# A change to a kernel

A Trainium2 kernel in Tile. Each change is traced through the code before it is run; then its result is given, and at the end why.

## The inputs

From the reference program:

~~~python
kernel_name = 'mk_xattn_ffn_d4_seqx_r8_9a5f14'
~~~

The reference program's inputs, by name, type and shape:

~~~text
x: float32 [32, 64, 256]
ctx_2048: float32 [32, 64, 256]
L0_xattn_gamma: float32 []
L0_ffn_gate_w: float32 [704, 256]
L0_ffn_up_w: float32 [704, 256]
L0_ffn_down_w: float32 [256, 704]
L0_ffn_gate_s: float32 [704]
L0_ffn_up_s: float32 [704]
L0_ffn_down_s: float32 [256]
L1_xattn_Wq: float32 [256, 256]
L1_xattn_bq: float32 [256]
L1_xattn_Wkv: float32 [256, 512]
L1_xattn_bkv: float32 [512]
L1_xattn_Wp: float32 [256, 256]
L1_xattn_bp: float32 [256]
L1_ffn_wq: float32 [256, 2048]
L1_ffn_bq: float32 [2048]
L1_ffn_wk: float32 [256, 2048]
L1_ffn_bk: float32 [2048]
L1_ffn_wv: float32 [256, 2048]
L1_ffn_bv: float32 [2048]
L1_ffn_wo: float32 [2048, 256]
L1_ffn_bo: float32 [256]
L1_ffn_ln1_w: float32 [256]
L1_ffn_ln1_b: float32 [256]
L1_ffn_ln2_w: float32 [256]
L1_ffn_ln2_b: float32 [256]
L1_ffn_w_gate: float32 [256, 4]
L1_ffn_we1: float32 [4, 256, 256]
L1_ffn_be1: float32 [4, 256]
L1_ffn_we2: float32 [4, 256, 256]
L1_ffn_be2: float32 [4, 256]
L2_xattn_w_in: float32 [192, 64]
L2_xattn_b_in: float32 [192]
L2_xattn_w_out: float32 [64, 64]
L2_xattn_b_out: float32 [64]
L2_xattn_w_ct: float32 [64, 64]
L2_xattn_b_ct: float32 [64]
L2_ffn_w1: float32 [1024, 256]
L2_ffn_g1: float32 [256]
L2_ffn_w2: float32 [1024, 256]
L2_ffn_g2: float32 [256]
L2_ffn_w3: float32 [256, 1024]
L2_ffn_g3: float32 [1024]
L3_ffn_gate_w: float32 [8, 256]
L3_ffn_w_gate: float32 [8, 256, 176]
L3_ffn_w_up: float32 [8, 256, 176]
L3_ffn_w_down: float32 [8, 176, 256]
L3_ffn_sw_gate: float32 [256, 352]
L3_ffn_sw_up: float32 [256, 352]
L3_ffn_sw_down: float32 [352, 256]
~~~

## The kernel

This version passes the check below. Parts that the changes do not touch are left out, as marked.

~~~python
from contextlib import ExitStack
import numpy as np
import concourse.bass as bass
import concourse.tile as tile
from concourse import mybir
from concourse._compat import with_exitstack
F32 = mybir.dt.float32
BF = mybir.dt.bfloat16
I16 = mybir.dt.int16
AF = mybir.ActivationFunctionType
ALU = mybir.AluOpType
AX = mybir.AxisListType
PSUM = bass.MemoryType.PSUM
P = 128
T = 2048
D = 256
NT = T // P
NG = 4
RND = 1.5 * 2.0**23
NEG = -1.0e30
# ... lines 21 to 23 left out
def tile_net(ctx: ExitStack, tc: tile.TileContext, a: dict, out: bass.AP):
    nc = tc.nc
    V, S, G, PE = nc.vector, nc.scalar, nc.gpsimd, nc.tensor
    def bc(ap, axis, shape):
        return ap.unsqueeze(axis).to_broadcast(shape)
    const = ctx.enter_context(tc.tile_pool(name="const", bufs=1, side="left"))
# ... lines 30 to 39 left out
    xs = [const.tile([P, D], F32, name=f"x{i}") for i in range(NT)]
    cs = [const.tile([P, D], F32, name=f"c{i}") for i in range(NT)]
    def fetch(i):
        nc.sync.dma_start(xs[i], a["x"][i * P : (i + 1) * P, :])
        nc.sync.dma_start(cs[i], a["ctx_2048"][i * P : (i + 1) * P, :])
    AHEAD = 5
    for i in range(AHEAD if STAGES[0] == "A" else NT):
        fetch(i)
    pending = []
    def ln_stats(pool, srcs):
        n = len(srcs)
        mv = pool.tile([P, n, 2], F32, name="mv")
        for j, src in enumerate(srcs):
            st = pool.tile([P, 6], F32, name="bnst")
            V.bn_stats(st, src)
            V.bn_aggr(mv[:, j, :], st)
        ve = pool.tile([P, n], F32, name="ve")
        V.tensor_scalar(ve, mv[:, :, 1], 1e-5, None, ALU.add)
        rstd = pool.tile([P, n], F32, name="rstd")
        G.tensor_tensor(rstd, ve, mhalf[:, :n], ALU.pow)
        return mv, rstd
    def ln_apply(dst, src, mv, rstd, j):
        V.tensor_scalar(dst, src, mv[:, j, 0:1], rstd[:, j : j + 1], ALU.subtract, ALU.mult)
    def transpose_to(psum, src, tag, name):
        tp = psum.tile([P, 2, P], F32, tag=tag, name=name)
        for c in range(2):
            PE.transpose(tp[:, c, :], src[:, c * P : (c + 1) * P], ident)
        return tp
    def bcast_row(pool, src, n, name):
        t = pool.tile([P, n], F32, name=name)
        nc.sync.dma_start(t, src.partition_broadcast(P) if len(src.shape) == 1 else src.to_broadcast([P, n]))
        return t
    def load(pool, shape, src, name, eng=None):
        t = pool.tile(shape, F32, name=name)
        (eng or nc.sync).dma_start(t, src)
# ... lines 75 to 87 left out
            masks.append(s)
            vals.append(m)
            if k == 0:
                cur = pool.tile([P, n, e], F32, name="t2p")
                V.scalar_tensor_tensor(cur, s, -4.0, p, ALU.mult, ALU.add)
        return masks, vals
    def softmax_small(pool, logits, n, e):
        m = pool.tile([P, n], F32, name="smm")
        V.tensor_reduce(m, logits, AX.X, ALU.max)
        d = pool.tile([P, n, e], F32, name="smd")
        V.tensor_tensor(d, logits, bc(m, 2, [P, n, e]), ALU.subtract)
        S.activation(d, d, AF.Exp)
        s = pool.tile([P, n], F32, name="sms")
        V.tensor_reduce(s, d, AX.X, ALU.add)
        V.reciprocal(s, s)
        p = pool.tile([P, n, e], F32, name="smp")
        V.tensor_tensor(p, d, bc(s, 2, [P, n, e]), ALU.mult)
        return p
    def attention_constants(pool):
        k = {}
        sel3 = pool.tile([P, 16, P], BF, name="sel3")
        G.memset(sel3[0:96], 1.0)
        G.memset(sel3[96:P], 0.0)
        for t in range(3):
            G.affine_select(
                sel3[32 * t : 32 * t + 32], sel3[32 * t : 32 * t + 32], [[-1, 16], [0, P]], ALU.is_equal, 0.0,
                base=0, channel_multiplier=1,
            )
        k["sel3"] = sel3
        k["vmo"], k["nm3"] = [], []
        for b in range(2):
            vmo = pool.tile([P, 2, 4, 160], F32, name=f"vmo{b}")
            V.memset(vmo, 0.0)
            for lc in range(2):
                for q in range(4):
                    o = 32 * q + (8 * q + 16) % 32
                    V.memset(vmo[:, lc, :, o : o + 8], 1.0)
            k["vmo"].append(vmo)
            nm3 = pool.tile([P, D], BF, name=f"nm3{b}")
            V.memset(nm3, 0.0)
            k["nm3"].append(nm3)
        k["st"] = []
        for b in range(4):
            pair = {}
            for kind in "qk":
                pair[kind] = pool.tile([P, 16, D], BF, name=f"st{kind}{b}")
                (V if kind == "q" else G).memset(pair[kind][64:P], 0.0)
            k["st"].append(pair)
        i3 = ident.rearrange("p (c m) -> p c m", m=32)
        k["shift"], k["mask"] = [], []
        for r in range(2):
            sh = pool.tile([P, 4, 32], F32, name=f"shift{r}")
            G.memset(sh, 0.0)
            G.tensor_copy(sh[:, :, 16 * r : 16 * r + 16], i3[:, :, 16 - 16 * r : 32 - 16 * r])
            k["shift"].append(sh.rearrange("p c m -> p (c m)"))
        for r in range(2):
            m = pool.tile([P, 1], F32, name=f"mask{r}")
            V.tensor_reduce(m, k["shift"][1 - r], AX.X, ALU.add)
            k["mask"].append(m)
        return k
    def values_of(vmo, lc):
        return vmo[:, lc].rearrange("p c (q z) -> p c q z", z=40)[:, :, :, 0:8]
# ... lines 150 to 162 stand in the diff
        st = k["st"][i % 4][kind]
        for a_ in range(3):
            for b_ in range(3):
# ... lines 166 to 172 stand in the diff
        qr = banded(band)
        negm = pool.tile([P, 2, 16], F32, name="negm")
        for qc in range(2):
            lo, hi = qr[qc]
            for hp in range(8):
                sc = psum.tile([P, 2, D], F32, tag="s1", name=f"s1_{i}_{qc}_{hp}", bufs=2)
                if band is not None:
                    PE.matmul(
                        sc[:, :, lo:hi], identb, band[:, qc, :, lo:hi], start=True, stop=False, skip_group_check=True,
                    )
                for hh in range(2):
                    PE.matmul(
                        sc[:, hh, lo:hi], qs[:, 2 * hp + hh, qc * P : (qc + 1) * P], ks[:, 2 * hp + hh, lo:hi],
                        start=band is None, stop=True, skip_group_check=band is not None,
                    )
                V.tensor_reduce(negm[:, qc, 2 * hp : 2 * hp + 2], sc[:, :, lo:hi], AX.X, ALU.max, negate=True)
                yield
        tp = psum.tile([P, 2, P], F32, tag="tp", name=f"nmT_{i}")
        for qc in range(2):
# ... lines 192 to 200 stand in the diff
        G.tensor_tensor(nm3[64:80], r, t, ALU.subtract)
        nms[i] = nm3
        yield
    def attend_unit(pool, psum, k, qs, ks, nm3, band, scale, i, u):
        q, lc = divmod(u, 2)
        lo, hi = banded(band)[lc]
        sc = psum.tile([P, 4, D], F32, tag="s2", name=f"s2_{i}_{u}", bufs=2)
        for c in range(4):
# ... lines 209 to 214 stand in the diff
            if lc == 0:
                parts = [((0, 64), 64, 1, -1), ((64, 192), 64 - 64, -1, 1)]
            else:
                parts = [((64, 192), 64 - 128 + 64, 1, -1), ((192, 256), 64 + 128 - 192, -1, 1)]
            for (s0, s1), base, step, chan in parts:
                G.affine_select(
# ... lines 221 to 227 stand in the diff
        for c in range(4):
            PE.matmul(
                o[32 * c : 32 * c + 32, q // 2, lo:hi], vmo[:, lc, c, 32 * q : 32 * q + 32], e[:, c, lo:hi],
                start=u == 0, stop=q % 2 == 1 and lc == 1, skip_group_check=True,
            )
    def normalised(pool, psum, k, oc, i):
# ... lines 234 to 280 stand in the diff
    def run_A(w, side):
        with ExitStack() as es:
            cp = es.enter_context(tc.tile_pool(name="Ac", bufs=1, side=side))
            pool = es.enter_context(tc.tile_pool(name="Aw", bufs=2, side=side))
            dram = es.enter_context(tc.tile_pool(name="Ad", bufs=4, space=bass.MemoryType.DRAM))
            psum = es.enter_context(tc.tile_pool(name="Ap", bufs=1, space=PSUM))
            k = attention_constants(cp)
            st = {}
            def prepare(i):
                if i + AHEAD < NT:
# ... lines 291 to 314 stand in the diff
            w[nm] = load(wp, [P, 2, 704], a[f"L0_ffn_{nm}_w"].rearrange("(c p) n -> p c n", p=P), f"w{nm}")
            w[nm + "_s"] = load(wp, [P, 6], a[f"L0_ffn_{nm}_s"], f"s{nm}")
        dn = wp.tile([P, 6, D], F32, name="wdown")
        nc.sync.dma_start(dn[:, 0:5, :], a["L0_ffn_down_w"][0:640, :].rearrange("(c p) n -> p c n", p=P))
        nc.sync.dma_start(dn[0:64, 5, :], a["L0_ffn_down_w"][640:704, :])
        w["down"] = dn
        w["down_s"] = bcast_row(wp, a["L0_ffn_down_s"], D, "sdown")
        return w
    def run_B(w, side):
        with tc.tile_pool(name="Bw", bufs=2, side=side) as pool, tc.tile_pool(
            name="Bp", bufs=2, space=PSUM
        ) as psum:
            for g in range(NG):
                ids = range(4 * g, 4 * g + 4)
                xnT = norm_T(pool, psum, ids)
                hT = pool.tile([P, 6, 512], F32, name="hT")
                for ic in range(6):
                    m = P if ic < 5 else 64
                    gp = psum.tile([P, 512], F32, name="gp")
                    up = psum.tile([P, 512], F32, name="up")
                    for t, nm in ((gp, "gate"), (up, "up")):
                        for c in range(2):
                            PE.matmul(
                                t[:m], w[nm][:, c, ic * P : ic * P + m], xnT[:, c, :], start=c == 0, stop=c == 1
                            )
                    sg = pool.tile([P, 512], F32, name="sg")
                    S.activation(sg[:m], gp[:m], AF.Silu, scale=w["gate_s"][:m, ic : ic + 1])
                    V.scalar_tensor_tensor(
                        hT[:m, ic, :], up[:m], w["up_s"][:m, ic : ic + 1], sg[:m], ALU.mult, ALU.mult
                    )
                for j, i in enumerate(ids):
                    op = psum.tile([P, D], F32, name="op")
                    for ic in range(6):
                        m = P if ic < 5 else 64
                        PE.matmul(
                            op, hT[:m, ic, j * P : (j + 1) * P], w["down"][:m, ic, :], start=ic == 0, stop=ic == 5
                        )
                    t = pool.tile([P, D], F32, name="t")
                    V.tensor_tensor(t, op, w["down_s"], ALU.mult)
                    G.tensor_tensor(xs[i], xs[i], t, ALU.add)
    def norm_T(pool, psum, ids, src=None, wb=None, keep=None):
        src = xs if src is None else src
        mv, rstd = ln_stats(pool, [src[i] for i in ids])
        xnT = pool.tile([P, 2, 512], F32, name="xnT")
        for j, i in enumerate(ids):
            xn = pool.tile([P, D], F32, name="xn")
            ln_apply(xn, src[i], mv, rstd, j)
            if keep is not None:
                keep(i, xn)
            tp = transpose_to(psum, xn, "tp", f"xnT_{i}")
            dst = xnT[:, :, j * P : (j + 1) * P]
            if wb is None:
                S.copy(dst, tp)
            else:
                for c in range(2):
                    S.activation(
                        dst[:, c, :], tp[:, c, :], AF.Identity, bias=wb[1][:, c : c + 1], scale=wb[0][:, c : c + 1]
                    )
        return xnT
    def load_C(wp):
        w = {}
        w["q"] = load(wp, [P, 2, D], a["L1_xattn_Wq"].rearrange("(c p) n -> p c n", p=P), "wq")
# ... lines 377 to 386 left out
    def run_C(w, side):
        H, HD = 16, 16
        with ExitStack() as es:
            qkp = es.enter_context(tc.tile_pool(name="Cqk", bufs=1, side=side))
            kT = qkp.tile([P, 8, T], BF, name="kT")
            vz = qkp.tile([P, NT, 4, 4, 64], BF, name="vz")
# ... lines 393 to 397 left out
            S.mul(w["q"], w["q"], 0.25)
            S.mul(w["bq"], w["bq"], 0.25)
            def scales(pool, t, nm):
# ... lines 401 to 407 left out
                V.reciprocal(rs, s)
                return s, rs
            with tc.tile_pool(name="C1v", bufs=1, side=side) as vp, tc.tile_pool(
                name="C1w", bufs=3, side=side
            ) as pool, tc.tile_pool(name="C1p", bufs=2, space=PSUM) as psum:
                vall = vp.tile([P, NT, D], F32, name="vall")
                for i in range(NT):
                    tp = transpose_to(psum, cs[i], "tp", f"cT_{i}")
                    cT = pool.tile([P, 2, P], F32, name="cT")
                    S.copy(cT, tp)
# ... lines 418 to 430 left out
                    S.copy(kp[:, :, 0, :], k3)
                    G.tensor_tensor(k3, k3, kp[:, :, 0, :], ALU.subtract)
                    S.copy(kp[:, :, 1, :], k3)
# ... lines 434 to 455 left out
                V.reciprocal(rsv, svb)
# ... lines 457 to 463 left out
                for i in range(NT):
# ... lines 465 to 470 left out
            with tc.tile_pool(name="C2w", bufs=1, side=side) as pool, tc.tile_pool(
                name="C2s", bufs=2, side=side
            ) as small, tc.tile_pool(name="C2e", bufs=2, side=side) as ep, tc.tile_pool(
                name="C2p", bufs=1, space=PSUM
            ) as psum, tc.manual_schedule():
                sq, nsq, sums, av = {}, {}, {}, {}
                def queries(i):
                    mv, rstd = ln_stats(pool, [xs[i]])
                    yield
                    xn = pool.tile([P, D], F32, name="xn")
                    ln_apply(xn, xs[i], mv, rstd, 0)
                    yield
                    tp = transpose_to(psum, xn, "tp", f"xnT_{i}")
                    xnT = pool.tile([P, 2, P], F32, name="xnT")
                    S.copy(xnT, tp)
                    yield
                    qp_ = psum.tile([P, D], F32, tag="tp", name=f"qps_{i}")
                    for c in range(2):
                        PE.matmul(qp_, xnT[:, c, :], w["q"][:, c, :], start=c == 0, stop=c == 1)
                    yield
# ... lines 491 to 497 left out
                    yield
                    qi = pool.tile([P, H, 4, HD], BF, name="qi")
                    V.tensor_scalar(qi, bc(q3, 2, [P, H, 4, HD]), RND, RND, ALU.add, ALU.subtract)
                    yield
                    tb = psum.tile([P, 8, P], BF, tag="tp", name=f"qTp_{i}")
# ... lines 503 to 506 left out
                    yield
                    z = qz[i % 2].rearrange("p (a b) t -> p a b t", b=2)
                    for b in range(2):
                        S.copy(z[64 * b : 64 * b + 64, :, b, :], tb[64 * b : 64 * b + 64])
                        yield
                def output(i):
                    avs = pool.tile([P, 4, P], F32, name="avs")
                    S.copy(avs, av[i])
                    yield
                    rs = small.tile([P, H], F32, name="rs")
                    V.tensor_tensor(rs, sums[i][:, 0, :], sums[i][:, 1, :], ALU.add)
                    V.reciprocal(rs, rs)
                    yield
                    tp = psum.tile([P, P], F32, tag="tp", name=f"rsT_{i}")
                    PE.transpose(tp[0:H, :], rs, ident)
                    rsT = small.tile([H, P], F32, name="rsT")
                    S.copy(rsT, tp[0:H, :])
                    yield
                    rb = psum.tile([P, 4, P], F32, tag="tp", name=f"rb_{i}")
# ... lines 526 to 530 left out
                    yield
                    V.tensor_tensor(avs, avs, rb, ALU.mult)
                    yield
                    op = psum.tile([P, D], F32, tag="tp", name=f"op_{i}")
                    for q in range(4):
                        PE.matmul(op, avs[:, q, :], w["p"][:, q, :], start=q == 0, stop=q == 3)
                    yield
                    t = pool.tile([P, D], F32, name="t")
                    V.tensor_tensor(t, op, w["bp"], ALU.add)
                    G.tensor_tensor(xs[i], xs[i], t, ALU.add)
                    yield
                def scores(n, part):
                    i, h = divmod(n, H)
                    sc = psum.tile([P, 1024], F32, tag=f"sc{part}", name=f"sc{part}_{n}", bufs=2 - part)
# ... lines 545 to 551 left out
                def product(n, eT):
                    i, h = divmod(n, H)
                    if h == 0:
                        av[i] = psum.tile([P, 4, P], F32, name=f"av_{i}", tag="av", bufs=1)
                    for kt in range(NT):
                        r0 = 64 * (kt % 2)
                        PE.matmul(
                            av[i][r0 : r0 + 64, h // 4, :], vz[:, kt, h // 4, h % 4, :], eT[:, kt, :],
                            start=h == 0 and kt < 2, stop=h == H - 1 and kt >= NT - 2, skip_group_check=True,
                        )
                for _ in queries(0):
                    pass
                N = NT * H
# ... lines 565 to 567 left out
                qs = out_ = iter(())
                for n in range(N + LAG):
                    i, h = divmod(n, H)
                    if h == 0 and i + 1 < NT:
                        qs = queries(i + 1)
                    if n < N:
                        if h == 0:
                            sums[i] = small.tile([P, 2, H], F32, name="sums", bufs=3)
                        mx = ep.tile([P, 2], F32, name="mx")
                        e = ep.tile([P, 1024], F32, name="e")
                        a_, b_ = sca.pop(n), scb.pop(n)
                        V.tensor_reduce(mx[:, 0:1], a_, AX.X, ALU.max)
                        V.tensor_scalar(e, b_, 1.0, mx[:, 0:1], ALU.mult, ALU.max, accum_out=mx[:, 1:2])
                        nb = ep.tile([P, 1], F32, name="nb")
                        V.tensor_scalar(nb, mx[:, 1:2], nsq[i][:, h : h + 1], LN255, ALU.mult, ALU.add)
                        ei = ep.tile([P, T], I16, name="ei")
                        for part, src in ((0, a_), (1, e)):
                            S.activation(
                                ei[:, part * 1024 : part * 1024 + 1024], src, AF.Exp, bias=nb,
                                scale=sq[i][:, h : h + 1], accum_out=sums[i][:, part, h : h + 1],
# ... lines 588 to 591 left out
                    if n - 1 in eis:
                        eb = ep.tile([P, T], BF, name="eb", bufs=3)
                        G.tensor_copy(eb, eis.pop(n - 1))
                        eTs[n - 1] = ep.tile([P, NT, P], BF, name="eT", bufs=4)
                        nc.sync.dma_start_transpose(eTs[n - 1], eb)
                    if n >= LAG:
                        product(n - LAG, eTs.pop(n - LAG))
                        if (n - LAG) % H == H - 1:
                            out_ = output((n - LAG) // H)
                    next(out_, None)
                    if h in (0, 1, 2, 3, 5, 7, 9, 10, 11):
                        next(qs, None)
                for _ in out_:
                    pass
# ... lines 606 to 618 left out
    def run_D(w, side):
        with tc.tile_pool(name="Dh", bufs=1, side=side) as hpool:
# ... lines 621 to 624 left out
            hs = [hpool.tile([P, D], F32, name=f"h{i}") for i in range(NT)]
            run_D_attention(w, side, hs)
            run_D_moe(w, side, hs)
    def run_D_attention(w, side, hs):
        scale = 1.0 / float(np.sqrt(128.0))
        NU = 64
        with ExitStack() as es:
            tpool = es.enter_context(tc.tile_pool(name="Dt", bufs=1, side=side))
            wpool = es.enter_context(tc.tile_pool(name="Dws", bufs=2, side=side))
            pool = es.enter_context(tc.tile_pool(name="Dw", bufs=2, side=side))
            psum = es.enter_context(tc.tile_pool(name="Dp", bufs=1, space=PSUM))
# ... lines 636 to 638 left out
            def inputs(g):
                ids = range(4 * g, 4 * g + 4)
                mv, rstd = ln_stats(pool, [xs[i] for i in ids])
                for j, i in enumerate(ids):
                    ln_apply(hs[i], xs[i], mv, rstd, j)
                mv, rstd = ln_stats(pool, [hs[i] for i in ids])
                for j, i in enumerate(ids):
                    hn = pool.tile([P, D], F32, name="hn")
                    ln_apply(hn, hs[i], mv, rstd, j)
                    G.tensor_tensor(hs[i], hs[i], w["bo"], ALU.add)
                    tp = transpose_to(psum, hn, "tp", f"hnTp_{i}")
                    for c in range(2):
                        S.activation(
                            hnT[g][:, c, j * P : (j + 1) * P], tp[:, c, :], AF.Identity,
                            bias=w["ln1_b"][:, c : c + 1], scale=w["ln1_w"][:, c : c + 1],
# ... lines 654 to 664 left out
            def values(b, j):
                hg, g = divmod(b, NG)
                if j == 0:
                    vs[b] = pool.tile([P, 4, 512], F32, name="v", bufs=3)
                wv = weights_of(hg)[0]
                vp = psum.tile([P, 512], F32, tag="vy", name="vp", bufs=2)
                for c in range(2):
                    PE.matmul(vp, hnT[g][:, c, j * P : (j + 1) * P], wv[:, c, :], start=c == 0, stop=c == 1)
                S.copy(vs[b][:, j, :], vp)
            def projections(u):
                b, hh = divmod(u, 4)
                hg, g = divmod(b, NG)
                h = 4 * hg + hh
                _, wq, wk, _ = weights_of(hg)
                qks[u] = []
                for nm, wt, bias in (("q", wq, w["bq"]), ("k", wk, w["bk"])):
# ... lines 681 to 686 left out
                    for h0, h1 in ((0, 64), (64, 0)):
                        S.activation(
# ... lines 689 to 693 left out
            def scores(u):
                qr, kr = qks.pop(u)
# ... lines 696 to 700 left out
                mx = pool.tile([P, 4], F32, name="mx")
                V.tensor_reduce(mx, sp, AX.X, ALU.max)
                s = pool.tile([P, 4, P], F32, name="s", bufs=3)
                V.tensor_tensor(s, sp, bc(mx, 2, [P, 4, P]), ALU.subtract)
                S.activation(s, s, AF.Exp, scale=scale)
                sm = pool.tile([P, 4], F32, name="sm")
                V.tensor_reduce(sm, s, AX.X, ALU.add)
                V.reciprocal(sm, sm)
                V.tensor_tensor(s, s, bc(sm, 2, [P, 4, P]), ALU.mult)
                ss[u] = s
            def transposed(u):
                s = ss.pop(u)
                tp = psum.tile([P, 4, P], F32, tag="tp", name="sTp")
# ... lines 714 to 716 left out
                S.copy(pTs[u], tp)
            def product(u):
                b, hh = divmod(u, 4)
                h = 4 * (b // NG) + hh
                pT = pTs.pop(u)
# ... lines 722 to 729 left out
                S.activation(oTs[b][:, hh, :], op, AF.Identity, bias=w["bvT"][:, h : h + 1])
            def output(b, j):
                hg, g = divmod(b, NG)
# ... lines 733 to 740 left out
            for j in range(4):
                values(0, j)
            for u in range(NU + 8):
                b, hh = divmod(u, 4)
# ... lines 745 to 752 left out
                if u < NU:
# ... lines 754 to 756 left out
                    if b + 1 < NU // 4:
                        values(b + 1, hh)
    def run_D_moe(w, side, hs):
        with tc.tile_pool(name="DMw", bufs=2, side=side) as pool, tc.tile_pool(
            name="DMp", bufs=2, space=PSUM
        ) as psum:
            for g in range(NG):
                ids = range(4 * g, 4 * g + 4)
                hT = norm_T(pool, psum, ids, src=hs, wb=(w["ln2_w"], w["ln2_b"]))
                gp = psum.tile([P, 4, 4], F32, tag="tp", name="gpl")
                for j in range(4):
                    for c in range(2):
                        PE.matmul(
                            gp[:, j, :], hT[:, c, j * P : (j + 1) * P], w["gate"][:, c, :], start=c == 0, stop=c == 1
                        )
                raw = softmax_small(pool, gp, 4, 4)
                (s1, s2), (m1, m2) = top2(pool, raw, 4, 4)
                e2 = pool.tile([P, 4], F32, name="e2")
                V.tensor_tensor(e2, m2, m1, ALU.subtract)
                S.activation(e2, e2, AF.Exp)
                w1 = pool.tile([P, 4], F32, name="w1")
                V.tensor_scalar(w1, e2, 1.0, None, ALU.add)
                V.reciprocal(w1, w1)
                V.tensor_tensor(e2, e2, w1, ALU.mult)
                V.tensor_tensor(s1, s1, bc(w1, 2, [P, 4, 4]), ALU.mult)
                V.tensor_tensor(s2, s2, bc(e2, 2, [P, 4, 4]), ALU.mult)
                comb = pool.tile([P, 4, 4], F32, name="comb")
                V.tensor_tensor(comb, s1, s2, ALU.add)
                for e in range(4):
                    hm = pool.tile([P, 2, 512], F32, name="hm")
                    for ic in range(2):
                        hp_ = psum.tile([P, 512], F32, name="hmp")
                        for c in range(2):
                            PE.matmul(
                                hp_, w["we1"][:, c, e, ic * P : (ic + 1) * P], hT[:, c, :], start=c == 0, stop=c == 1
                            )
                        S.activation(hm[:, ic, :], hp_, AF.Gelu, bias=w["be1"][:, e, ic : ic + 1])
                    for j, i in enumerate(ids):
                        ep = psum.tile([P, D], F32, name="ep")
                        for ic in range(2):
                            PE.matmul(
                                ep, hm[:, ic, j * P : (j + 1) * P], w["we2"][:, e, ic, :], start=ic == 0, stop=False
                            )
                        PE.matmul(ep, ones[0:1, :], w["be2"][:, e, :], start=False, stop=True)
                        V.scalar_tensor_tensor(hs[i], ep, comb[:, j, e : e + 1], hs[i], ALU.mult, ALU.add)
                for i in ids:
                    G.tensor_tensor(xs[i], xs[i], hs[i], ALU.add)
    def load_E(wp):
        w = {}
        w["band"] = load(wp, [P, 2, D], a["c_band"], "band")
        for nm in ("b_in", "b_out", "b_ct"):
            w[nm] = load(wp, [P, 3 if nm == "b_in" else 1], a[f"L2_xattn_{nm}"], nm)
        w["bv"] = bcast_row(wp, a["L2_xattn_bv"], P, "ebv")
        bd = wp.tile([P, 5, P], F32, name="bd")
        G.memset(bd, 0.0)
        for h0 in (0, 64):
            rows = slice(h0, h0 + 64)
            nc.sync.dma_start(
                bd[rows, 0:3, h0 : h0 + 64], a["L2_xattn_w_in"].rearrange("i (t o) -> i t o", t=3)
            )
            nc.sync.dma_start(bd[rows, 3, h0 : h0 + 64], a["L2_xattn_w_out"])
            nc.sync.dma_start(bd[rows, 4, h0 : h0 + 64], a["L2_xattn_w_ct"])
        w["bd"] = bd
        return w
    def run_E(w, side):
        bd = w["bd"]
        with ExitStack() as es:
            cp = es.enter_context(tc.tile_pool(name="Ec", bufs=1, side=side))
            pool = es.enter_context(tc.tile_pool(name="Ew", bufs=2, side=side))
            dram = es.enter_context(tc.tile_pool(name="Ed", bufs=4, space=bass.MemoryType.DRAM))
            psum = es.enter_context(tc.tile_pool(name="Ep", bufs=1, space=PSUM))
            k = attention_constants(cp)
            band = cp.tile([P, 2, 2, D], BF, name="bandb")
# ... lines 830 to 873 stand in the diff
        w["w2"] = load(wp, [P, 2, 1024], a["L2_ffn_w2"].rearrange("(c p) n -> p c n", p=P), "fw2")
        w["w3"] = load(wp, [P, 8, D], a["L2_ffn_w3"].rearrange("(c p) n -> p c n", p=P), "fw3")
        w["g1"] = bcast_row(wp, a["L2_ffn_g1"], D, "fg1")
        w["g2"] = bcast_row(wp, a["L2_ffn_g2"], D, "fg2")
        w["g3"] = bcast_row(wp, a["L2_ffn_g3"], 1024, "fg3")
        return w
    def run_F(w, side):
        with tc.tile_pool(name="Ft", bufs=1, side=side) as tpool, tc.tile_pool(
            name="Fw", bufs=2, side=side
        ) as pool, tc.tile_pool(name="Fp", bufs=2, space=PSUM) as psum:
            raw = [w[f"w{k}"].rearrange("p c n -> p (c n)") for k in (1, 2, 3)]
            part = tpool.tile([P, 3], F32, name="wpart")
            for k in range(3):
                V.tensor_reduce(part[:, k : k + 1], raw[k], AX.X, ALU.add, apply_absolute_value=True)
            tot = psum.tile([P, 3], F32, tag="tb", name="wtot")
            PE.matmul(tot, ones, part, start=True, stop=True)
            sw = tpool.tile([P, 3], F32, name="wscale")
            V.tensor_scalar(sw, tot, 1.0 / (1024.0 * 256.0), None, ALU.mult)
            rw = tpool.tile([P, 3], F32, name="wrecip")
            V.tensor_scalar(rw, sw, 1e-8, None, ALU.add)
            V.reciprocal(rw, rw)
            at = tpool.tile([P, 3], F32, name="watanh")
            a2 = tpool.tile([P, 3], F32, name="watanh2")
            S.activation(at, sw, AF.Ln, bias=1.0)
            S.activation(a2, sw, AF.Ln, bias=1.0, scale=-1.0)
            V.tensor_tensor(at, at, a2, ALU.subtract)
            V.tensor_scalar(at, at, 0.5 / 127.0, None, ALU.mult)
            tern = []
            for k in range(3):
                tq = tpool.tile([P, 2048], BF, name=f"tern{k}")
                for hf in range(2):
                    hs_ = slice(hf * 1024, (hf + 1) * 1024)
                    th = pool.tile([P, 1024], F32, name="th")
                    S.activation(th, raw[k][:, hs_], AF.Tanh, scale=rw[:, k : k + 1])
                    lo = pool.tile([P, 1024], F32, name="lo")
                    G.tensor_scalar(lo, th, -0.5, 1.0, ALU.is_lt, ALU.mult)
                    V.scalar_tensor_tensor(tq[:, hs_], th, 0.5, lo, ALU.is_gt, ALU.subtract)
                tern.append(tq)
            t1 = tern[0].rearrange("p (c n) -> p c n", c=2)
            t2 = tern[1].rearrange("p (c n) -> p c n", c=2)
            t3 = tern[2].rearrange("p (c n) -> p c n", c=8)
            def rms(src, n, nm):
                ss = pool.tile([P, 1], F32, name=f"ss{nm}")
                junk = pool.tile([P, n], F32, name=f"junk{nm}")
                S.activation(junk, src, AF.Square, accum_out=ss)
                V.tensor_scalar(ss, ss, 1.0 / n, 1e-8, ALU.mult, ALU.add)
                rr = pool.tile([P, 1], F32, name=f"rr{nm}")
                G.tensor_tensor(rr, ss, mhalf[:, 0:1], ALU.pow)
                return rr
            def quantised(src, rr, gain, n, k, nm):
                xr = pool.tile([P, n], F32, name=f"xr{nm}")
                V.scalar_tensor_tensor(xr, src, rr, gain, ALU.mult, ALU.mult)
                am = pool.tile([P, 1], F32, name=f"am{nm}")
                V.tensor_reduce(am, xr, AX.X, ALU.max, apply_absolute_value=True)
                V.tensor_scalar(am, am, 1e-4, None, ALU.max)
                sc = pool.tile([P, 1], F32, name=f"sc{nm}")
                V.reciprocal(sc, am)
                V.tensor_scalar(sc, sc, 127.0, None, ALU.mult)
                V.tensor_scalar(xr, xr, sc, RND, ALU.mult, ALU.add)
                xi = pool.tile([P, n], BF, name=f"xi{nm}")
                V.tensor_scalar(xi, xr, RND, None, ALU.subtract)
# ... lines 935 to 937 left out
            for g in range(NG):
                ids = range(4 * g, 4 * g + 4)
                mv, rstd = ln_stats(pool, [xs[i] for i in ids])
                for j, i in enumerate(ids):
                    xn = pool.tile([P, D], F32, name="xn")
                    ln_apply(xn, xs[i], mv, rstd, j)
                    rr = rms(xn, D, "a")
                    xT, dqs = [], []
                    for k, gain in ((0, w["g1"]), (1, w["g2"])):
                        xi, dq = quantised(xn, rr, gain, D, k, f"a{k}")
                        tb = psum.tile([P, 2, P], BF, tag="tb", name=f"xiT{k}_{i}")
# ... lines 949 to 951 left out
                        S.copy(xt_, tb)
# ... lines 953 to 955 left out
                    for nh in range(2):
# ... lines 957 to 964 left out
                        S.activation(sl, ps[0], AF.Silu, scale=dqs[0])
# ... lines 966 to 972 left out
                    S.copy(hiT, tb)
# ... lines 974 to 976 left out
                    V.scalar_tensor_tensor(xs[i], op, dq, xs[i], ALU.mult, ALU.add)
    def load_G(wp):
        return {}
    def run_G(w, side):
        with tc.tile_pool(name="Gw", bufs=2, side=side) as pool, tc.tile_pool(
            name="Gp", bufs=2, space=PSUM
        ) as psum:
            for g in range(NG):
                ids = range(4 * g, 4 * g + 4)
                mv, rstd = ln_stats(pool, [xs[i] for i in ids])
                for j, i in enumerate(ids):
                    q = pool.tile([P, D], F32, name="q")
                    ln_apply(q, xs[i], mv, rstd, j)
                    tp = transpose_to(psum, cs[i], "tp", f"gcT_{i}")
# ... lines 991 to 993 left out
                    for b in range(2):
                        rows = slice(64 * b, 64 * b + 64)
                        sp = psum.tile([P, 2, D], F32, tag=f"sp{b}", name=f"sp{b}")
                        for nc_ in range(2):
                            PE.matmul(
                                sp[:, nc_, :], q[rows, nc_ * P : (nc_ + 1) * P], cs[i][rows, :], start=True, stop=True
                            )
                        sg = pool.tile([P, 2, D], F32, name=f"sg{b}")
                        S.activation(sg, sp, AF.Sigmoid, scale=0.125)
# ... lines 1003 to 1010 left out
                    V.tensor_tensor(xs[i], xs[i], op, ALU.add)
# ... lines 1012 to 1029 left out
    def run_H(w, side):
        with ExitStack() as es:
            cp = es.enter_context(tc.tile_pool(name="Hc", bufs=1, side=side))
            pool = es.enter_context(tc.tile_pool(name="Hw", bufs=2, side=side))
            psum = es.enter_context(tc.tile_pool(name="Hp", bufs=1, space=PSUM))
# ... lines 1035 to 1045 left out
            def routed(g):
                ids = range(4 * g, 4 * g + 4)
                xnT = norm_T(pool, psum, ids)
                gp = psum.tile([P, 4, 8], F32, tag="tp", name="hgp")
# ... lines 1050 to 1055 left out
                (s1, s2), _ = top2(pool, sc, 4, 8)
# ... lines 1057 to 1059 left out
                tp = psum.tile([P, 4, P], F32, tag="tp", name="combT")
                for j in range(4):
                    PE.transpose(tp[0:8, j, :], comb[:, j, :], ident)
                src = tp[0:8].rearrange("e j t -> e (j t)")
# ... lines 1064 to 1066 left out
                S.copy(sh[0:8], src)
                V.tensor_tensor(r, src, sh[0:8], ALU.subtract)
# ... lines 1069 to 1072 left out
            def down(g, ch, m, hm, outs):
# ... lines 1074 to 1078 left out
                if ch == 13:
                    for j in range(4):
                        i = 4 * g + j
                        V.tensor_tensor(xs[i], xs[i], outs[j // 2][:, j % 2, :], ALU.add)
            late = None
            nxt = routed(0)
            for g in range(NG):
                xnT, sh = nxt
                outs = None
                for ch in range(14):
# ... lines 1089 to 1099 left out
                    if late is not None:
                        down(*late)
                    sl = pool.tile([P, 512], F32, name="sl")
                    S.activation(sl[:m], ps[0][:m], AF.Silu)
# ... lines 1104 to 1107 left out
                    if ch == 0:
                        outs = [psum.tile([P, 2, D], F32, tag=f"out{b}", name=f"hout{b}_{g}") for b in range(2)]
# ... lines 1110 to 1115 left out
    def weights(k):
        side = "left" if k % 2 == 0 else "right"
        es = ExitStack()
        wp = es.enter_context(tc.tile_pool(name=f"W{STAGES[k]}", bufs=1, side=side))
        return es, loads[STAGES[k]](wp), side
# ... lines 1121 to 1132 left out
    for i in range(NT):
        nc.sync.dma_start(out[i * P : (i + 1) * P, :], xs[i])
def _constants():
# ... lines 1136 to 1143 left out
    band = np.where(np.abs(q - np.arange(D)[None, None, :]) <= 64, 0.0, NEG).astype(f)
    same = (p[:, None] // 64) == (p[None, :] // 64)
# ... lines 1146 to 1152 left out
    return dict(
        c_ident=ident, c_rowmask=rowmask, c_colmask=colmask, c_sel=sel, c_rev=rev, c_band=band,
# ... lines 1155 to 1187 left out
def kernel(**inputs):
    import concourse.bacc as _bacc
    from concourse.bass_utils import run_bass_kernel_spmd as _run
    nc = _bacc.Bacc("TRN2", target_bir_lowering=False, num_devices=1)
    arrays, aps = {}, {}
    for name, v in _laid_out(inputs).items():
        arrays[f"in_{name}"] = v
        aps[name] = nc.dram_tensor(f"in_{name}", v.shape, mybir.dt.from_np(v.dtype), kind="ExternalInput").ap()
    out = nc.dram_tensor("out", (T, D), F32, kind="ExternalOutput").ap()
# ... lines 1197 to 1200 left out
~~~

## The check

Each version is built for the chip and then run in the instruction-level simulator with its race detector on. The run must end, and the outputs must be finite and agree with the reference within bounds. A version can fail by a data race, a semaphore race, a deadlock, NaN or inf, wrong values, a read of memory that it has not written, or a refusal by the build. The simulator fills memory that was never written with NaN and refuses most reads of bytes that still belong to an earlier tile. Tile gives a tile its slot at its first write; tiles of one tag take their slots in the order in which the code first writes them, while other ready work may be reordered; a deadlock over slots is found when the kernel is built.

## Change 1, to the kernel above

~~~diff
--- before.py
+++ after.py
@@ -150,13 +150,10 @@
     def stacked(pool, k, dram, src, kind, i):
         t3 = pool.tile([P, 3, D], BF, name=f"t3{kind}")
         r = pool.tile([P, D], F32, name=f"tr{kind}")
-        yield
         G.tensor_copy(t3[:, 0, :], src)
-        yield
         G.tensor_tensor(r, src, t3[:, 0, :], ALU.subtract)
         yield
         G.tensor_copy(t3[:, 1, :], r)
-        yield
         G.tensor_tensor(t3[:, 2, :], r, t3[:, 1, :], ALU.subtract)
         d3 = dram.tile([P, 3, D], BF, name=f"d3{kind}")
         nc.sync.dma_start(d3, t3)
@@ -166,7 +163,7 @@
                 t = a_ if kind == "q" else b_
                 m = 24 * a_ + 8 * b_
                 nc.sync.dma_start(st[m : m + 8], d3[:, t, :].rearrange("(h d) c -> d h c", d=8))
-        return st
+        yield
     def banded(band):
         return [(0, 192), (64, 256)] if band is not None else [(0, D), (0, D)]
     def score_maxima(pool, psum, k, qs, ks, band, i, nms):
@@ -192,9 +189,10 @@
             PE.transpose(tp[0:16, qc, :], negm[:, qc, :], ident)
         src = tp[0:16].rearrange("h c t -> h (c t)")
         nm3 = k["nm3"][i % 2]
+        S.copy(nm3[0:16], src)
+        yield
         r = pool.tile([16, D], F32, name="nmr")
         t = pool.tile([16, D], BF, name="nmt")
-        S.copy(nm3[0:16], src)
         V.tensor_tensor(r, src, nm3[0:16], ALU.subtract)
         G.tensor_copy(t, r)
         G.tensor_copy(nm3[32:48], t)
@@ -209,6 +207,8 @@
             h = 4 * c + q
             PE.matmul(sc[:, c, lo:hi], ks[:, h, lc * P : (lc + 1) * P], qs[:, h, lo:hi], start=True, stop=False)
             PE.matmul(sc[:, c, lo:hi], k["sel3"][:, h, :], nm3[:, lo:hi], start=False, stop=True)
+            if c == 1:
+                yield
         e = pool.tile([P, 4, D], F32, name="e", bufs=4)
         S.activation(e[:, :, lo:hi], sc[:, :, lo:hi], AF.Exp, scale=scale)
         if band is not None:
@@ -221,7 +221,7 @@
                     e[:, :, s0:s1], e[:, :, s0:s1], [[0, 4], [step, s1 - s0]], ALU.is_ge, 0.0,
                     base=base, channel_multiplier=chan,
                 )
-        return e
+        yield e
     def product_unit(o, vmo, e, band, u):
         q, lc = divmod(u, 2)
         lo, hi = banded(band)[lc]
@@ -234,47 +234,69 @@
         den = psum.tile([P, D], F32, tag="tp", name=f"den_{i}")
         for r in range(2):
             PE.matmul(den, k["shift"][r], oc[:, r, :], start=r == 0, stop=r == 1)
+        yield
         rd = pool.tile([P, D], F32, name="rd")
-        V.reciprocal(rd, den)
+        for c in range(2):
+            V.reciprocal(rd[:, c * P : (c + 1) * P], den[:, c * P : (c + 1) * P])
+            yield
         num = pool.tile([P, D], F32, name="num")
         V.tensor_scalar(num, oc[:, 0, :], k["mask"][0], None, ALU.mult)
         V.scalar_tensor_tensor(num, oc[:, 1, :], k["mask"][1], num, ALU.mult, ALU.add)
+        yield
         V.tensor_tensor(rd, num, rd, ALU.mult)
-        yield
         return rd
-    def attention_slots(pool, psum, k, band, scale, prepare, maxima, operands, finish):
-        es, o, nms = {}, {}, {}
-        idle = iter(())
-        fin = idle
+    def attention_slots(pool, psum, k, band, scale, prepare, values, finish):
+        es, o, nms, gens = {}, {}, {}, {}
+        def advance(g):
+            next(g, None)
+        def operands(i):
+            return k["st"][i % 4]["q"], k["st"][i % 4]["k"]
         with tc.manual_schedule():
-            for s in range(NT + 4):
-                i = s - 3
-                ms = idle
-                pr = prepare(s) if s < NT else idle
-                for u in range(8):
-                    if 0 <= i < NT:
-                        qs, ks = operands(i)
-                        es[i, u] = attend_unit(pool, psum, k, qs, ks, nms[i], band, scale, i, u)
-                    last = (i, u - 1) if u else (i - 1, 7)
-                    if last in es:
-                        if last[1] == 0:
-                            o[last[0]] = psum.tile([P, 2, D], F32, tag="o", name=f"o_{last[0]}", bufs=1)
-                        product_unit(o[last[0]], k["vmo"][last[0] % 2], es.pop(last), band, last[1])
-                        if last[1] == 7:
-                            oc = pool.tile([P, 2, D], F32, name="oc")
-                            S.copy(oc, o.pop(last[0]))
-                            fin = finish(last[0], oc)
-                    if u == 0 and 0 <= s - 2 < NT:
-                        ms = maxima(s - 2, nms)
-                    if u in (2, 4, 7):
-                        next(fin, None)
-                    for _ in range((1, 1, 0, 1, 2, 2, 2, 2)[u]):
-                        next(pr, None)
-                    for _ in range(3 if u < 5 else 1):
-                        next(ms, None)
-                for rest in (pr, ms):
-                    for _ in rest:
-                        pass
+            for t in range(-2, 8 * NT + 47):
+                def tile_at(offset):
+                    i, r = divmod(t - offset, 8)
+                    return i if r == 0 and 0 <= i < NT else None
+                def within(offset):
+                    i, r = divmod(t - offset, 8)
+                    return (i, r) if 0 <= i < NT else None
+                prod, att, mx = within(30), within(28), within(16)
+                if (i := tile_at(38)) is not None:
+                    oc = pool.tile([P, 2, D], F32, name="oc")
+                    S.copy(oc, o.pop(i))
+                    gens["f", i] = finish(i, oc)
+                if (i := tile_at(-2)) is not None:
+                    gens["p", i] = prepare(i)
+                if (i := tile_at(16)) is not None:
+                    gens["m", i] = score_maxima(pool, psum, k, *operands(i), band, i, nms)
+                if (i := tile_at(21)) is not None:
+                    gens["v", i] = values(i)
+                    advance(gens["v", i])
+                for kind, offset in (("m", 26), ("f", 39), ("m", 25), ("p", 2), ("p", 3), ("f", 44), ("f", 46)):
+                    if (i := tile_at(offset)) is not None:
+                        advance(gens[kind, i])
+                if att:
+                    i, u = att
+                    unit = attend_unit(pool, psum, k, *operands(i), nms[i], band, scale, i, u)
+                    advance(unit)
+                if mx:
+                    advance(gens["m", mx[0]])
+                for kind, offset in (
+                    ("f", 39), ("f", 40), ("p", -2), ("p", 1), ("f", 42), ("p", 4), ("f", 43), ("p", 5),
+                    ("f", 45), ("p", 6), ("f", 46), ("p", 7),
+                ):
+                    if (i := tile_at(offset)) is not None:
+                        advance(gens[kind, i])
+                if att:
+                    es[att] = next(unit)
+                if prod:
+                    i, u = prod
+                    if u == 0:
+                        o[i] = psum.tile([P, 2, D], F32, tag="o", name=f"o_{i}", bufs=1)
+                    product_unit(o[i], k["vmo"][i % 2], es.pop(prod), band, u)
+                if mx:
+                    advance(gens["m", mx[0]])
+                if (i := tile_at(21)) is not None:
+                    advance(gens["v", i])
     SCALE8 = 1.0 / float(np.sqrt(np.float32(8.0)))
     def load_A(wp):
         return {"gamma": load(wp, [P, 1], a["L0_xattn_gamma"].to_broadcast([P, 1]), "gamma")}
@@ -291,24 +313,28 @@
                     fetch(i + AHEAD)
                 if i == 3:
                     pending.pop()()
-                if i % 4 == 0:
-                    st["ln"] = ln_stats(pool, [xs[j] for j in range(i, i + 4)])
+                ln = ln_stats(pool, [xs[i]])
+                yield
                 q = pool.tile([P, D], F32, name="q")
-                ln_apply(q, xs[i], *st["ln"], i % 4)
-                qs = yield from stacked(pool, k, dram, q, "q", i)
-                ks = yield from stacked(pool, k, dram, cs[i], "k", i)
-                st[i] = qs, ks
-            def maxima(i, nms):
+                ln_apply(q, xs[i], *ln, 0)
+                yield
+                yield
+                yield
+                yield from stacked(pool, k, dram, q, "q", i)
+                yield from stacked(pool, k, dram, cs[i], "k", i)
+            def values(i):
                 tp = transpose_to(psum, cs[i], "tp", f"cT_{i}")
+                yield
                 for lc in range(2):
                     V.tensor_copy(
                         values_of(k["vmo"][i % 2], lc), tp[:, lc, :].rearrange("p (c q d) -> p c q d", c=4, q=4)
                     )
-                return score_maxima(pool, psum, k, *st[i], None, i, nms)
+                yield
             def finish(i, oc):
                 rd = yield from normalised(pool, psum, k, oc, i)
                 V.scalar_tensor_tensor(xs[i], rd, w["gamma"], xs[i], ALU.mult, ALU.add)
-            attention_slots(pool, psum, k, None, SCALE8, prepare, maxima, lambda i: st[i], finish)
+                yield
+            attention_slots(pool, psum, k, None, SCALE8, prepare, values, finish)
     def load_B(wp):
         w = {}
         for nm in ("gate", "up"):
@@ -830,44 +856,50 @@
             V.tensor_copy(band, bc(w["band"], 2, [P, 2, 2, D]))
             st = {}
             def prepare(i):
-                if i % 4 == 0:
-                    st["ln"] = ln_stats(pool, [xs[j] for j in range(i, i + 4)])
-                xn = pool.tile([P, D], F32, name="xn")
-                ln_apply(xn, xs[i], *st["ln"], i % 4)
+                ln = ln_stats(pool, [xs[i]])
+                yield
+                xn = pool.tile([P, D], F32, name="xn", bufs=4)
+                ln_apply(xn, xs[i], *ln, 0)
+                st[i] = xn
+                yield
                 fs = []
                 for t, nm in ((0, "q"), (1, "k")):
-                    yield
                     pp = psum.tile([P, D], F32, tag="tp", name=f"{nm}p_{i}")
                     PE.matmul(pp, bd[:, t, :], xn, start=True, stop=True)
                     f = pool.tile([P, D], F32, name=f"f{nm}")
                     S.activation(f, pp, AF.Identity, bias=w["b_in"][:, t : t + 1])
                     fs.append(f)
-                qs = yield from stacked(pool, k, dram, fs[0], "q", i)
-                ks = yield from stacked(pool, k, dram, fs[1], "k", i)
-                st[i] = qs, ks, xn
-            def maxima(i, nms):
-                qs, ks, xn = st[i]
+                    yield
+                yield from stacked(pool, k, dram, fs[0], "q", i)
+                yield from stacked(pool, k, dram, fs[1], "k", i)
+            def values(i):
+                xn = st[i]
                 vp = psum.tile([P, 2, P], F32, tag="tp", name=f"vp_{i}")
                 for lc in range(2):
                     PE.matmul(vp[:, lc, :], xn[:, lc * P : (lc + 1) * P], bd[:, 2, :], start=True, stop=True)
+                yield
                 for lc in range(2):
                     V.tensor_tensor(
                         values_of(k["vmo"][i % 2], lc), vp[:, lc, :].rearrange("p (c q d) -> p c q d", c=4, q=4),
                         w["bv"].rearrange("p (c q d) -> p c q d", c=4, q=4), ALU.add,
                     )
-                return score_maxima(pool, psum, k, qs, ks, band, i, nms)
+                yield
             def finish(i, oc):
                 rd = yield from normalised(pool, psum, k, oc, i)
+                yield
                 o2 = psum.tile([P, D], F32, tag="tp", name=f"o2_{i}")
                 PE.matmul(o2, bd[:, 3, :], rd, start=True, stop=True)
                 y = pool.tile([P, D], F32, name="y")
                 S.activation(y, o2, AF.Relu, bias=w["b_out"])
+                yield
                 G.tensor_tensor(y, y, cs[i], ALU.mult)
                 yield
                 o3 = psum.tile([P, D], F32, tag="tp", name=f"o3_{i}")
                 PE.matmul(o3, bd[:, 4, :], y, start=True, stop=True)
+                yield
                 V.scalar_tensor_tensor(xs[i], o3, w["b_ct"], xs[i], ALU.add, ALU.add)
-            attention_slots(pool, psum, k, band, SCALE8, prepare, maxima, lambda i: st[i][:2], finish)
+                yield
+            attention_slots(pool, psum, k, band, SCALE8, prepare, values, finish)
     def load_F(wp):
         w = {}
         w["w1"] = load(wp, [P, 2, 1024], a["L2_ffn_w1"].rearrange("(c p) n -> p c n", p=P), "fw1")
~~~

### Trace

1. Hunks in order.
 - `stacked`: yields removed, one yield at the end, no return value. Touches `t3`, `tr`, DRAM `d3`, `k["st"]`.
 - `score_maxima`: `S.copy(nm3[0:16], src)` now precedes a new yield. Touches PSUM tag `tp` and `nm3`.
 - `attend_unit`: becomes a generator with a yield after `c == 1` and `yield e`.
 - `normalised`: more yields, reciprocal in two halves of 128 columns.
 - `attention_slots`: new loop over `t` from -2 to 174 with offsets per kind. Touches `o`, `es`, `nms`, `vmo`.
 - A: `ln_stats` per tile, new `values`, `finish` with a yield.
 - E: the same, `xn` with `bufs=4`, more yields in `finish`.

2. Are there enough advances for `prepare`? They fall at offsets -2, 1, 2, 3, 4, 5, 6, 7, eight in all. In A the yields are: after stats, after `ln_apply`, two empty ones, two in `stacked` q, two in `stacked` k, so eight. The q DMAs are issued at 8i+5, the k DMAs at 8i+7. In E the empty ones give way to the q projection (8i+2) and the k projection (8i+3), again eight. Nothing is left unissued.

3. Maxima: `within(16)` advances twice per slot, t = 8i+16 to 8i+23, 16 advances against 2 x 8 yields. The 17th, at 8i+25, does the transposes and the copy. The 18th, at 8i+26, reaches `nms[i] = nm3`. The first `attend_unit` of tile i is at 8i+28, so `nms[i]` exists.

4. Finish: advances come at 39 (first list), 39 (second list), 40, 42, 43, 44, 45, 46, 46, nine. A has five yields: den, half 0, half 1, num, then the `xs` update at 43. E has nine: those first four, `rd` product (43), o2 with Relu (44), multiply by `cs` (45), o3 (46 first list), `xs` update (46 second list). For i=15 the last is t=166, below 175. All updates of `xs` are issued.

5. Generator keys: `"p"` is made at -2, `"m"` at 16, `"v"` at 21, `"f"` at 38, each before its first advance. For i=0, t=-2 gives divmod(0, 8) = (0, 0). For t=5, `tile_at(39)` gives a negative i and returns None. `advance(unit)` stops at `c == 1`; `next(unit)` then gives `e`, since no other yield lies between. `es[att]` holds a tile.

6. PSUM tag `tp` has the pool's `bufs=1`. Banks: s1 2 x 2 KiB, s2 2 x 4 KiB, o 2 KiB, tp 2 KiB, so 2+4+1+1 = 8. Does a second `tp` tile get written between the first write and last read of another? That could be a slot deadlock under the manual order. By residue mod 8:
 - `den`: written at residue 7 in the first list, read at 7 second list and at 0 second list. At 7 `p7` only does the last part of `stacked`; nothing else at 0 takes `tp`.
 - Maxima transposes: written at residue 1 by `("m", 25)`, last read at residue 2 by `("m", 26)`, the first entry of the list. Between them `p1` only runs `ln_apply`. E's q projection, `("p", 2)`, comes after `("m", 26)` in the same list.
 - k projection: residue 3, written and read in one advance.
 - o2: residue 4, one advance.
 - values: written near the top of residue 5, read at its end. Between are `p5` (DMAs) and `f45` (a GpSimd multiply); neither uses `tp`.
 - o3: residue 6 first list to `("f", 46)` second list. Between them `p-2` is statistics; `p6` follows and only splits k.
 No overlap at any residue.

7. `o` with `bufs=1`: products of tile i run 8i+30 to 8i+37. At 8i+38 `S.copy(oc, o.pop(i))` stands at the top, and tile i+1's `o` is first written lower in that slot. The copy precedes it. `start=u == 0` still comes first in each bank and quadrant, and units stay in order, so the accumulate bits behave as before.

8. In `attend_unit` the yield falls between c=1 and c=2, after c=1's `stop=True` matmul. No group is open over it, and other work goes to other banks. Tag s2 is released inside the slot by the Exp.

9. `e` with `bufs=4`: made at 28+u, used at 30+u; three are live before the product. One to spare.

10. `vmo[i % 2]`: values of tile i are written at the end of slot 8i+21. The last product of tile i-2 is at 8(i-2)+37 = 8i+21, the same slot. The product call stands above the closing `advance(gens["v", i])`, so the write follows the read in code order, and Tile makes it wait. First use by tile i is 8i+30.

11. `k["st"][i % 4]`: new DMAs at 8i+5. Tile i-4 is read by attends through 8(i-4)+35 = 8i+3, and its maxima are earlier. Tile i reads from 8i+16. Both directions stand in code order. The DRAM `d3` tiles are written and read in one advance.

12. `nm3`: tile i+2 writes at 8i+41, tile i reads through 8i+35. `negm` is live 8i+16 to 8i+25; the next starts at 8i+24, so two live in two slots. Rows 0:16 of `nm3` are copied before `V.tensor_tensor(r, src, nm3[0:16])`, which has one PSUM input.

13. E's `xn`: written 8i+1, last read by `values` at 8i+21. Tiles i+1 (8i+9) and i+2 (8i+17) are live too: three of four. `mv`/`rstd`: 8i-2 to 8i+1, two slots. `rd`: 8i+39 to 8i+44, next at 8i+47. `oc`: 38 to 42. `y`: 44 to 46. All fit.

14. Space in E grows by 2 KiB for `xn`. Estimate: xs and cs 32768, Ec about 84032, Ew about 48640, E weights about 5200, F weights, if already loaded, 30720, so about 201360 plus small constants, some left out. Against about 208 KiB there is room for about 11 KB, more than 5 KiB above the visible sum.

15. A's statistics: `ln_stats(pool, [xs[i]])` needs only `xs[i]`, fetched five tiles ahead; `mhalf[:, :1]` and `mv[:, 0, 0:1]` have matching shapes. The `xs[i]` update at 8i+43 is after every read of `xs[i]`. Each row's arithmetic is unchanged.

16. Weighing: advances cover the yields everywhere, and every read follows its write in code order. The riskiest access is the values write into `vmo[i % 2]` in the slot of tile i-2's last product, closed by the final `advance(gens["v", i])` standing below `product_unit`. Second is the single `tp` slot, closed by `("m", 26)` preceding `("p", 2)`. What is left is unseen constants and builder behaviour. The forecast is a pass.

Verdict before the run: it passes the check (chance of passing: 90 in 100).

### Result

The version passed the check. It also gave the right result on a Trainium2 chip.

## Why change 1 passed

A near version deadlocked:

~~~text
DeadlockException: Deadlock detected!
Tile qp_3_21012 (needed by I-21013, InstMatmult from kernel.py::868) is waiting for a slot of tag 'tp' of pool 'Ep' (bufs=1); all of that tag's slots are held by nmT_0_20996.
If the tiles on a line above must be live at the same time, raise bufs= for their tag or give some of them another tag.
  line 1229, in kernel: with tile.TileContext(nc) as tc:
~~~

From that version to this one:

~~~diff
--- before.py
+++ after.py
@@ -272,5 +272,5 @@
                     gens["v", i] = values(i)
                     advance(gens["v", i])
-                for kind, offset in (("f", 39), ("m", 25), ("p", 2), ("p", 3), ("f", 44), ("f", 46)):
+                for kind, offset in (("m", 26), ("f", 39), ("m", 25), ("p", 2), ("p", 3), ("f", 44), ("f", 46)):
                     if (i := tile_at(offset)) is not None:
                         advance(gens[kind, i])
@@ -282,5 +282,5 @@
                     advance(gens["m", mx[0]])
                 for kind, offset in (
-                    ("f", 39), ("f", 40), ("m", 26), ("p", -2), ("p", 1), ("f", 42), ("p", 4), ("f", 43), ("p", 5),
+                    ("f", 39), ("f", 40), ("p", -2), ("p", 1), ("f", 42), ("p", 4), ("f", 43), ("p", 5),
                     ("f", 45), ("p", 6), ("f", 46), ("p", 7),
                 ):
~~~

The place most easily broken is the single slot of PSUM tag `tp`. In `score_maxima` the transposes write `nmT_{i}`. The new yield after `S.copy(nm3[0:16], src)` leaves it live until a later advance, where `V.tensor_tensor(r, src, nm3[0:16], ALU.subtract)` reads it last. That advance is `("m", 26)`.

Tile 3's q projection, `("p", 2)`, falls at t = 8·3+2 = 26, the same slot as tile 0's `("m", 26)`. Here `("m", 26)` heads the first list, so the last read of `nmT_0` stands before the first write of `qp_3`.

The near version kept `("m", 26)` in the second list, below `("p", 2)`. Its message names exactly this pair: `qp_3` waits for tag `tp` of pool `Ep` (bufs=1), held by `nmT_0`. The projection was ahead of the read that would free its slot. That `tc.manual_schedule()` keeps the written order, so the read could not be moved up, is likely; its definition is not printed.

The message names `Ep`, and the code shows why `Ap` is free of this pair: A's `prepare` uses no `tp` tile. The deciding rule, one slot that must be freed before the tag's next first write, comes from the message and the code's `bufs=1`.

The trace in hindsight. The forecast was right. Step 6 decided it: it walked `tp` by residue mod 8 and closed the q projection with "comes after `("m", 26)` in the same list", exactly the line in which the near version differs. Step 16 ranks the `vmo` write above `tp`; the near version shows that `tp` was the narrower margin. Steps 14 and 16 lean on constants left out and on builder behaviour; the pass settles that the space suffices and that the build finds no slot cycle. The run on the chip gave the right result too.

To carry over. When a change spreads generators over slots in a fixed order and several share a one-slot PSUM tag, list each tile's first write and last read per slot residue. Where two fall in one slot, check that the last read stands above the next first write in the list.
